# A change to a kernel

A Trainium2 kernel in raw Bass. Each change is traced through the code before it is run; then its result is given, and at the end why.

## The inputs

From the reference program:

~~~python
kernel_name = 'mk_hybrid_d4_jaxref_r8_b51f23'
~~~

The reference program's inputs, by name, type and shape:

~~~text
L0_attn_a_x: float32 [4, 1024, 128]
L0_attn_a_rms_w: float32 [128]
L0_attn_a_in_W: float32 [128, 512]
L0_attn_a_in_b: float32 [512]
L0_attn_a_conv_w: float32 [256, 4]
L0_attn_a_conv_b: float32 [256]
L0_attn_a_A_log: float32 [256, 16]
L0_attn_a_dbc_W: float32 [256, 48]
L0_attn_a_dbc_b: float32 [48]
L0_attn_a_dup_W: float32 [16, 256]
L0_attn_a_dup_b: float32 [256]
L0_attn_a_out_W: float32 [256, 128]
L0_attn_a_out_b: float32 [128]
L0_attn_b_W_attn: float32 [128, 384]
L0_attn_b_W_proj: float32 [128, 128]
L0_ffn_w_up: float32 [512, 128]
L0_ffn_w_down: float32 [128, 512]
L1_attn_a_wq: float32 [128, 128]
L1_attn_a_bq: float32 [128]
L1_attn_a_wk: float32 [128, 128]
L1_attn_a_bk: float32 [128]
L1_attn_a_wv: float32 [128, 128]
L1_attn_a_bv: float32 [128]
L1_attn_a_wo: float32 [128, 128]
L1_attn_a_bo: float32 [128]
L1_attn_b_Wq: float32 [128, 128]
L1_attn_b_bq: float32 [128]
L1_attn_b_Wk: float32 [128, 128]
L1_attn_b_bk: float32 [128]
L1_attn_b_Wv: float32 [128, 128]
L1_attn_b_bv: float32 [128]
L1_attn_b_Wo: float32 [128, 128]
L1_attn_b_bo: float32 [128]
L1_ffn_router_w: float32 [8, 128]
L1_ffn_expert_fc: float32 [8, 128, 512]
L1_ffn_expert_proj: float32 [8, 128, 512]
L2_attn_a_attn_W: float32 [128, 384]
L2_attn_a_attn_b: float32 [384]
L2_attn_a_out_W: float32 [128, 128]
L2_attn_a_out_b: float32 [128]
L2_attn_b_in_proj_w: float32 [800, 128]
L2_attn_b_conv_w: float32 [512, 4]
L2_attn_b_conv_b: float32 [512]
L2_attn_b_dt_bias: float32 [32]
L2_attn_b_A_log: float32 [32]
L2_attn_b_ln_w: float32 [256]
L2_attn_b_out_proj_w: float32 [128, 256]
L2_ffn_W1: float32 [512, 128]
L2_ffn_b1: float32 [512]
L2_ffn_W2: float32 [128, 512]
L2_ffn_b2: float32 [128]
L3_attn_a_Win: float32 [128, 128]
L3_attn_a_b_in: float32 [128]
L3_attn_a_Wg: float32 [128, 128]
L3_attn_a_bg: float32 [128]
L3_attn_a_Wout: float32 [128, 128]
L3_attn_a_bout: float32 [128]
L3_attn_a_convw: float32 [128, 3]
L3_attn_a_convb: float32 [128]
L3_attn_a_A: float32 [128, 16]
L3_attn_a_Wb: float32 [128, 16]
L3_attn_a_bb: float32 [16]
L3_attn_a_Wc: float32 [128, 16]
L3_attn_a_bc: float32 [16]
L3_attn_a_Wdt: float32 [128, 128]
L3_attn_a_bdt: float32 [128]
L3_attn_b_Wq: float32 [128, 64]
L3_attn_b_Wk: float32 [128, 16]
L3_attn_b_Wv: float32 [128, 32]
L3_attn_b_Wp: float32 [128, 128]
L3_attn_b_bp: float32 [128]
L3_ffn_w1_w: float32 [512, 128]
L3_ffn_w1_s: float32 [512]
L3_ffn_w2_w: float32 [512, 128]
L3_ffn_w2_s: float32 [512]
L3_ffn_h1_w: float32 [512, 512]
L3_ffn_h1_s: float32 [512]
L3_ffn_h2_w: float32 [512, 512]
L3_ffn_h2_s: float32 [512]
L3_ffn_w3_w: float32 [128, 512]
L3_ffn_w3_s: float32 [128]
~~~

## The kernel

This version passes the check below. Parts that the changes do not touch are left out, as marked.

~~~python
from contextlib import ExitStack, contextmanager
import numpy as np
import concourse.bass as bass
from concourse import mybir
ALU = mybir.AluOpType
ACT = mybir.ActivationFunctionType
AX = mybir.AxisListType
F32 = mybir.dt.float32
BF16 = mybir.dt.bfloat16
I32 = mybir.dt.int32
U32 = mybir.dt.uint32
ds = bass.ds
LAYERS = list(range(16))
P = 128
B, S, D = 4, 1024, 128
T = B * S
NT = 512
TILES = T // NT
NTOK = T // P
# ... lines 20 to 27 left out
        def sb(name, shape, dt=F32):
            return ctx.enter_context(nc.sbuf_tensor(f"{tag}_{name}", shape, dt))
        def ps(name, shape):
            return ctx.enter_context(nc.psum_tensor(f"{tag}_ps_{name}", shape, F32))
# ... lines 32 to 41 left out
        sb = lambda n, s, d=F32: ctx.enter_context(nc.sbuf_tensor(n, s, d))
        self.x = sb("x_res", [P, T])
        self.xn = sb("x_norm", [P, T])
        self.ident = sb("ident", [P, P])
# ... lines 46 to 55 left out
def load_consts(net):
    nc = net.nc
    with stage(nc, "init") as (sb, ps, sem):
        loaded = sem("loaded")
        with nc.Block() as block:
            @block.sync
            def _(sp):
                sp.dma_start(net.x[:, :], net.dram["x"]).then_inc(loaded, 16)
                sp.dma_start(net.ident[:, :], net.dram["ident"]).then_inc(loaded, 16)
# ... lines 65 to 74 left out
def store_out(net, out):
    nc = net.nc
    with stage(nc, "fin") as (sb, ps, sem):
        stored = sem("stored")
        with nc.Block() as block:
            @block.sync
            def _(sp):
                sp.dma_start(out, net.x[:, :]).then_inc(stored, 16)
                sp.wait_ge(stored, 16)
def layer_norm(net, tag, rms=None, loads=()):
    nc = net.nc
    x, xn = net.x, net.xn
    R = 4
# ... lines 88 to 180 left out
def ternary_ffn(net, tag, wup, wdn, rms_in, floor, b1=None, b2=None):
    nc, x, xn = net.nc, net.x, net.xn
    FC = 4
    NW = P * FC * P
    with stage(nc, tag) as (sb, ps, sem):
# ... lines 186 to 193 left out
        wt = [sb("q_up", [P, FC * P]), sb("q_down", [P, FC * P])]
# ... lines 195 to 200 left out
        y = sb("down", [P, T])
        msq = sb("mean_sq", [P, T]) if rms_in else None
        pw = ps("weight_sum", [P, NT])
        ph = ps("up", [P, 2, 2, NT])
        py = ps("down_acc", [P, 2, NT])
# ... lines 206 to 212 left out
        with nc.Block() as block:
            def down(pe, i, p):
                pe.wait_ge(gelu_done, 4 * i + 2 * p + 4)
                pe.wait_ge(dn_free, 2 * i + p + 1)
                for k in range(FC):
                    mm = nc.tensor.matmul(py[:, p, :], wt[1][:, k * P:(k + 1) * P], g[:, p, k, :],
                                          start=(k == 0), stop=(k == FC - 1))
                mm.then_inc(dn_ready, 1)
                if rms_in:
                    pe.wait_ge(ss_ready, 2 * i + p + 1)
                    nc.tensor.matmul(pm[:, :], net.ones[:, :], ssum[:, :], start=True, stop=True).then_inc(dn_ready, 1)
# ... lines 224 to 243 left out
            def _(act):
# ... lines 245 to 258 left out
                if rms_in:
# ... lines 260 to 262 left out
                    for k, (func, more) in enumerate(steps):
                        for q in range(4):
# ... lines 265 to 268 left out
                            part = msq[:, q * 2 * NT:(q + 1) * 2 * NT]
                            nc.scalar.activation(part, part, func, **more).then_inc(tail_a, 1)
            @block.vector
            def _(dve):
# ... lines 273 to 284 left out
                for m in range(2):
# ... lines 286 to 292 left out
                    nc.vector.tensor_tensor(wt[m][:, :], wt[m][:, :], w[m][:, :], ALU.subtract).then_inc(chain, 1)
                    n += 1
                    dve.wait_ge(chain, n)
                    nc.vector.tensor_tensor(wt[m][:, :], w[m][:, :], wt[m][:, :], ALU.add).then_inc(chain, 1)
# ... lines 297 to 305 left out
                with dve.Fori(0, TILES // 2) as i:
                    for p in range(2):
                        tok = ds((2 * i + p) * NT, NT)
                        if rms_in:
# ... lines 310 to 319 left out
                            nc.vector.tensor_copy(y[:, tok], py[:, p, :]).then_inc(x_ready, 1)
# ... lines 321 to 330 left out
                if rms_in:
                    for q in range(4):
                        part = slice(q * 2 * NT, (q + 1) * 2 * NT)
                        dve.wait_ge(tail_a, 12 + q + 1)
                        nc.vector.tensor_tensor(y[:, part], y[:, part], msq[:, part], ALU.mult).then_inc(tail_b, 1)
                    for q in range(4):
                        part = slice(q * 2 * NT, (q + 1) * 2 * NT)
                        dve.wait_ge(tail_b, q + 1)
                        nc.vector.tensor_tensor(x[:, part], x[:, part], y[:, part], ALU.add)
HEADS = 16
GROUPS = B * HEADS // 4
KT = S // P
PAIRS = ((0, 0), (0, 1), (0, 2), (1, 0), (1, 1), (2, 0))
AHEAD = 8
DECAY_SPAN = 384
def attention(net, tag, w, dq, scale, rope=False, alibi=False, decay=False, bias=False, out_bias=False):
    nc = net.nc
    r0 = 6 * dq + (9 if alibi else 0)
    parts = {n: nc.dram_tensor(f"{tag}_{n}_rows", (B * HEADS * 6 * dq, S), BF16, kind="Internal").ap() for n in "qk"}
# ... lines 350 to 352 left out
    with stage(nc, tag) as (sb, ps, sem):
        v = sb("v", [P, GROUPS, KT, 4, 9])
        qs, ks = ([sb(f"{n}_rows_sb{u}", [P, 2, S], BF16) for u in range(3)] for n in "qk")
# ... lines 356 to 361 left out
        def load_stack(sp, n):
            u = n % 3
            for n_, dst in (("q", qs[u]), ("k", ks[u])):
                src = parts[n_][n * 24 * dq:(n + 1) * 24 * dq, :].rearrange("(p i r) t -> i r p t", p=2, i=2)
                for i in range(2):
                    sp.dma_start(dst[64 * i:64 * i + 6 * dq, :, :], src[i]).then_inc(stack_in[u], 16)
            for i in range(2):
                sp.dma_start(qs[u][64 * i + r0:64 * i + r0 + 3, :, :],
                             net.dram["zero_rows"][:, 0:2, :]).then_inc(stack_in[u], 16)
                if alibi:
                    lines = net.dram["alibi_q"][n * 9:(n + 1) * 9].rearrange("r (p i) t -> i r p t", p=2)
                    sp.dma_start(qs[u][64 * i + 6 * dq:64 * i + r0, :, :], lines[i]).then_inc(stack_in[u], 16)
# ... lines 374 to 391 left out
def attn_project(net, tag, w, dq, rope, bias, decay, parts, v, qs, ks, load_stack, load_consts_):
    nc, xn, dram = net.nc, net.xn, net.dram
    R = HEADS * dq
    with stage(nc, tag + "_proj") as (sb, ps, sem):
# ... lines 396 to 409 left out
        part = sb("parts", [P, 2, 3, T], BF16)
        pq = ps("qk", [P, 4, NT])
        pv = ps("v", [P, 2, NT])
        mm_ready, mm_free, v_ready, v_free = (sem(n) for n in ("mm", "mm_free", "v_mm", "v_free"))
        val, hi, rest, mid, low, made, stored, t_free = (sem(n) for n in (
            "value", "hi", "rest", "mid", "low", "made", "stored", "t_free"))
        first_stored, rows_clear = sem("first_batch_stored"), sem("rows_clear")
        NW = len(ws)
        with nc.Block() as block:
            @block.sync
            def _(sp):
                sp.wait_ge(rows_clear, 6)
                load_consts_(sp)
                for b in range(B):
# ... lines 424 to 434 stand in the diff
                            load_stack(sp, n)
                sp.wait_ge(stored, 16 * 12 * (B - 1))
            @block.tensor
            def _(pe):
                with pe.Fori(0, TILES) as i:
# ... lines 440 to 493 left out
            def _(act):
                def first(b, m):
                    h, j = m // 2, m % 2
                    act.wait_ge(val, 4 * b + m + 1)
                    nc.scalar.activation(part[0:R, j, 0, ds(b * S + h * NT, NT)], t1[0:R, j, h, :],
                                         ACT.Copy).then_inc(hi, 1)
                def second(b, m):
                    h, j = m // 2, m % 2
# ... lines 502 to 513 stand in the diff
                for rows in (qs[2], ks[2]):
                    nc.gpsimd.memset(rows[:, :, :], 0.0).then_inc(rows_clear, 1)
                def remain(b, m):
                    h, j = m // 2, m % 2
                    pool.wait_ge(hi, 4 * b + m + 1)
                    nc.gpsimd.tensor_tensor(t1[0:R, j, h, :], t1[0:R, j, h, :], part[0:R, j, 0, ds(b * S + h * NT, NT)],
                                            ALU.subtract).then_inc(rest, 1)
                def third(b, m):
# ... lines 522 to 524 left out
                    nc.gpsimd.tensor_tensor(part[0:R, j, 2, tok], t1[0:R, j, h, :], part[0:R, j, 1, tok],
                                            ALU.subtract).then_inc(low, 1)
                with pool.Fori(0, B) as b:
                    for m in range(4):
                        remain(b, m)
                        if m:
                            third(b, m - 1)
                            pool.wait_ge(low, 4 * b + m)
                            pool.sem_inc(t_free, 1)
                    third(b, 3)
                    pool.wait_ge(low, 4 * b + 4)
                    pool.sem_inc(t_free, 1)
def attn_core(net, tag, w, dq, r0, scale, alibi, decay, out_bias, v, qs, ks, heads_out, sums, rsums, consts, c_in,
# ... lines 538 to 566 left out
    with stage(nc, tag + "_core") as (sb, ps, sem):
# ... lines 568 to 572 left out
        mpart = sb("max_parts", [32, 3, P], BF16)
# ... lines 574 to 580 left out
        packed = sb("inverse", [P, B, HEADS * S // P])
# ... lines 582 to 588 left out
        s_in, r_out, r_in = ([sem(f"{n}{b}") for b in range(B)] for n in ("sums_in", "inverse_out", "heads_in"))
        a_ready, a_free = sem("scores_a"), sem("scores_a_taken")
        b_ready, b_free = sem("scores_b"), sem("exp_done")
        m_chain, nm_ready, mp_ready, m_in = (sem(n) for n in ("max_chain", "neg_max", "max_parts", "max_rows_in"))
        acc_out, pv_done = sem("acc_out"), sem("pv_done")
        cut = sem("diagonal_cut")
        o_stored, dec_ready, z_ready = [sem(f"out_stored{u}") for u in range(2)], sem("decayed"), sem("acc_zeroed")
# ... lines 596 to 613 stand in the diff
                        sp.dma_start(heads_out[n * 32 + 8 * j:n * 32 + 8 * j + 8, :],
                                     oev[32 * j:32 * j + 8, n % 2, :]).then_inc(o_stored[n % 2], 16)
                        sp.dma_start(sums[n * 4 + j:n * 4 + j + 1, :],
# ... lines 617 to 624 left out
                def heads_back(b, h):
# ... lines 626 to 628 left out
                    sp.dma_start(r[0:8 * h, b, :], src.to_broadcast((h, P // HEADS, S))).then_inc(r_in[b], 16)
# ... lines 630 to 657 left out
            def _(pe):
# ... lines 659 to 679 left out
                def unit_a(e):
                    n, k = ORDER_A[e]
                    slot = pa[e % 2]
# ... lines 683 to 687 left out
                    if k == NA:
                        pe.wait_ge(nm_ready, n + 1)
                        nc.tensor.transpose(slot[0:32, 0, 0:P], nm[:, n % 2, :, :, :].rearrange("p i h k -> p (i h k)"),
                                            net.ident[:, :]).then_inc(a_ready, 1)
# ... lines 692 to 750 left out
                for n in range(GROUPS):
# ... lines 752 to 757 left out
                    pe.wait_ge(m_in, MIN * (n + 1))
# ... lines 759 to 828 left out
            def _(dve):
                nc.vector.memset(acc[:, :], 0.0).then_inc(z_ready, 1)
                nc.vector.memset(wo_last[:, :], 0.0).then_inc(w_clear, 1)
                def invert(b, h):
                    dve.wait_ge(s_in[b], 16)
                    nc.vector.reciprocal(packed[0:8 * h, b, :], packed[0:8 * h, b, :]).then_inc(inverted, 1)
                def scale_heads(t):
                    b, c = t // 2, t % 2 * NT
                    rows = slice(0, P if b < B - 1 else 96)
# ... lines 838 to 840 left out
                def late(e, kind, t):
# ... lines 842 to 848 left out
                    tok = slice(t * NT, (t + 1) * NT)
                    if out_bias:
                        nc.vector.scalar_tensor_tensor(x[:, tok], from_, bo[:, 0:1], x[:, tok],
# ... lines 852 to 857 stand in the diff
                    n, k = ORDER_A[e]
                    qt, p, c = UNITS_A[k]
                    to = nm[:, n % 2, :, p, qt] if qt < 4 else mc[:, n % 2, c, :, p, qt - 4]
# ... lines 861 to 869 left out
                def max_parts(e):
# ... lines 871 to 873 left out
                    if n:
                        dve.wait_ge(m_in, MIN * n)
                    nc.vector.tensor_copy(mpart[:, 0, :], t).then_inc(m_chain, 1)
                    dve.wait_ge(m_chain, 2 * n + 1)
                    nc.vector.tensor_tensor(mrest[:, :], t, mpart[:, 0, :], ALU.subtract).then_inc(a_free, 1)
                    dve.wait_ge(a_free, e + 1)
                    nc.vector.tensor_copy(mpart[:, 1, :], mrest[:, :]).then_inc(m_chain, 1)
                    dve.wait_ge(m_chain, 2 * n + 2)
                    nc.vector.tensor_tensor(mpart[:, 2, :], mrest[:, :], mpart[:, 1, :], ALU.subtract).then_inc(mp_ready, 1)
                for e in range(len(ORDER_A)):
                    n, k = ORDER_A[e]
                    if n in (6, 10, 14) and k == NA // 2:
                        invert(n // 4 - 1, HEADS)
                    if (n, k) == (GROUPS, 0):
# ... lines 888 to 894 stand in the diff
                        max_parts(e)
                    else:
# ... lines 897 to 906 stand in the diff
    yrow = nc.dram_tensor(f"{tag}_y_rows", (T, D), F32, kind="Internal").ap()
# ... lines 908 to 915 stand in the diff
        experts_route(net, tag + "_route", turn, fcon, bcon, at, owner, xrow)
        experts_slots(net, tag + "_slots", w, at, owner, xrow, yrow)
def experts_route(net, tag, turn, fcon, bcon, at, owner, xrow):
    nc, xn = net.nc, net.xn
    E, G = EXPERTS, 3
    NG = -(-NTOK // G)
    RING = 4
    with stage(nc, tag) as (sb, ps, sem):
        tok = sb("token_rows", [P, NTOK, P + E])
        rank = sb("rank", [P, NTOK, E])
        top = sb("top", [P, 2, NTOK, 1])
        eq = sb("is_top", [P, NTOK, E])
# ... lines 928 to 934 stand in the diff
        passed = sb("passed", [P, SLOTS])
        before = sb("tile_counts", [P, E, NTOK])
        place = sb("place", [P, E, NTOK])
        posf = sb("position_sum", [P, NTOK])
# ... lines 939 to 957 stand in the diff
        chain, hot_ready, sums_ready, tiles_copied, subhot_ready, lane_ready, tile_ready, rowhot_ready, found_ready = (
            sem(n) for n in ("chain", "hot", "sums", "tile_counts", "sub_hot", "lane_weighted", "tile_weighted",
                             "row_hot", "tokens"))
        with nc.Block() as block:
            @block.sync
            def _(sp):
                for g in range(NG):
# ... lines 965 to 968 left out
                    lo, hi = G * g, min(G * g + G, NTOK)
                    sp.dma_start(xrow[lo * P:hi * P, :].rearrange("(m p) d -> p m d", p=P),
                                 tok[:, lo:hi, 0:P]).then_inc(stored, 16)
                sp.wait_ge(stored, 16 * NG)
# ... lines 973 to 999 left out
            def _(act):
# ... lines 1001 to 1007 left out
                nc.scalar.copy(before[:, :, 1:NTOK], sums[:, 2, 0, :, 0:NTOK - 1]).then_inc(tiles_copied, 1)
                act.wait_ge(subhot_ready, 1)
                nc.scalar.activation(weight[:, :, 1, :], subhot[:, :, :], ACT.Copy, scale=lane).then_inc(lane_ready, 1)
            @block.vector
            def _(dve):
# ... lines 1013 to 1024 left out
                logits = tok[:, :, P:P + E]
                wide = lambda t: t.to_broadcast((P, NTOK, E))
# ... lines 1027 to 1032 left out
                nc.vector.tensor_reduce(top[:, 1, :, 0], eq[:, :, :], AX.X, ALU.max).then_inc(chain, 1)
                dve.wait_ge(chain, 4)
                nc.vector.tensor_tensor(hot[:, :, :].rearrange("p e m -> p m e"), eq[:, :, :], wide(top[:, 1, :, :]),
                                        ALU.is_equal).then_inc(hot_ready, 1)
# ... lines 1037 to 1043 stand in the diff
                dve.wait_ge(chain, 7)
                nc.vector.tensor_tensor_scan(first[:, 0, :], net.ones[:, 0:E + 1], need[:, :], 0.0, ALU.mult,
                                             ALU.add).then_inc(chain, 1)
                dve.wait_ge(chain, 8)
                nc.vector.tensor_scalar(before[:, :, 0], first[:, 0, 0:E], float(SLOT), None, ALU.mult).then_inc(chain, 1)
                dve.wait_ge(chain, 9)
                dve.wait_ge(tiles_copied, 1)
                nc.vector.tensor_tensor_scan(place[:, :, :].rearrange("p e m -> p (e m)"), again,
# ... lines 1052 to 1059 left out
                                        ALU.add).then_inc(chain, 1)
                dve.wait_ge(chain, 13)
                nc.vector.tensor_copy(pos[:, :], posf[:, :]).then_inc(chain, 1)
                dve.wait_ge(chain, 14)
# ... lines 1064 to 1071 stand in the diff
                    some = slice(8 * q, 8 * q + 8)
                    nc.vector.tensor_tensor(rowhot[:, some, :], row[:, some, :].to_broadcast((P, 8, P)),
                                            iota_row.rearrange("p (o c) -> p o c", o=1).to_broadcast((P, 8, P)),
                                            ALU.is_equal).then_inc(rowhot_ready, 1)
                    if q == 0:
                        dve.wait_ge(subhot_ready, 1)
                        nc.vector.tensor_tensor(weight[:, :, 0, :], subhot[:, :, :],
                                                tile_no.rearrange("p (m c) -> p m c", m=NTOK),
                                                ALU.mult).then_inc(tile_ready, 1)
                nc.vector.tensor_tensor(ended[:, :, :], first[:, :, 1:E + 1].to_broadcast((P, SLOTS, E)),
                                        slot_no.rearrange("p (j e) -> p j e", e=E), ALU.is_le).then_inc(chain, 1)
# ... lines 1083 to 1085 left out
                nc.vector.tensor_scalar(owner[:, :], passed[:, :], float(E - 1), None, ALU.min)
                dve.wait_ge(found_ready, 1)
                nc.vector.tensor_scalar(high[:, :], found[:, 0, :], float(P), float(T), ALU.mult,
                                        ALU.add).then_inc(chain, 1)
                dve.wait_ge(chain, 19)
# ... lines 1091 to 1108 stand in the diff
        scattered = [sem(f"scattered{n}") for n in range(YR)]
        loaded = [sem(f"weights{n}") for n in range(WR)]
        returned = [sem(f"returned{n}") for n in range(TILES)]
# ... lines 1112 to 1118 stand in the diff
                for j in range(SLOTS):
                    e = sp.value_load(owner[0:1, j:j + 1], min_val=0, max_val=EXPERTS - 1)
                    if j >= WR:
                        sp.wait_ge(py_ready, j - WR + 1)
# ... lines 1123 to 1151 stand in the diff
                    if j >= AHEAD:
                        scatter(j - AHEAD)
# ... lines 1154 to 1199 stand in the diff
            def _(act):
                def relu(j):
# ... lines 1202 to 1225 stand in the diff
                        x_in(j + 1)
                    dve.wait_ge(relu_done, j + 1)
                    if j >= 2:
                        dve.wait_ge(py_ready, j - 1)
                    nc.vector.tensor_tensor(h[:, j % 2, :, :], r[:, j % 2, :, :], r[:, j % 2, :, :],
# ... lines 1231 to 1237 stand in the diff
    with stage(nc, tag) as (sb, ps, sem):
        w12 = [sb("w1", [P, HC * P]), sb("w2", [P, HC * P])]
        wh = [sb("h1", [P, HC, HC * P]), sb("h2", [P, HC, HC * P])]
        w3 = sb("w3", [P, HC, P])
# ... lines 1242 to 1245 left out
        h0 = sb("gated", [P, HC, T])
        with stage(nc, tag + "_gate") as (sb2, ps2, sem2):
# ... lines 1248 to 1250 left out
            with nc.Block() as block:
                @block.tensor
                def _(pe):
                    with pe.Fori(0, TILES) as i:
                        for k in range(HC):
                            pe.wait_ge(done, HC * i + k + 1)
# ... lines 1257 to 1261 left out
                def _(act):
                    nc.scalar.preload_act_table_set("silu_and_others")
                    with act.Fori(0, TILES) as i:
                        for k in range(HC):
                            act.wait_ge(ready, HC * i + k + 1)
                            act.wait_ge(done, HC * i + k + 1)
# ... lines 1268 to 1270 left out
                def _(dve):
                    dve.sem_inc(done, 2)
                    with dve.Fori(0, TILES) as i:
                        for k in range(HC):
                            dve.wait_ge(silu, HC * i + k + 1)
# ... lines 1276 to 1280 left out
        py = ps("out", [P, 2, NT])
# ... lines 1282 to 1443 left out
def ssm_delta(net, tag, H, low_rank, a_is_log, xs, delta, bcp, dtb, dbb, acol, w_dbc, w_dt):
    nc = net.nc
    with stage(nc, tag + "_dt") as (sb, ps, sem):
# ... lines 1447 to 1456 left out
        stored, paced = sem("parts_stored"), sem("paced")
        d_ready, mx_done, abs_done, exp_done, log_done, delta_done, a_ready = (sem(n) for n in (
            "delta_product", "delta_biased", "abs", "exp", "log", "delta", "a_exp"))
        with nc.Block() as block:
# ... lines 1461 to 1478 left out
            def _(act):
                nc.scalar.preload_act_table_set("natural_log_exp_and_others")
                act.sem_inc(low_done, 2)
                act.sem_inc(stored, 2)
# ... lines 1483 to 1485 left out
                with act.Fori(0, TILES // 2) as i:
                    for p in range(2):
# ... lines 1488 to 1490 left out
                        act.wait_ge(stored, t + 1)
                        nc.scalar.activation(hi[0:96, p, :], z[0:96, p, :], ACT.Copy).then_inc(hi_done, 1)
                    for p in range(2):
# ... lines 1494 to 1500 left out
                        nc.scalar.activation(bcp[32:64, ds(t * NT, NT)], mid[32:64, p, :], ACT.Copy).then_inc(stored, 1)
# ... lines 1502 to 1555 left out
    R, RS = 2, 4
# ... lines 1557 to 1663 left out
def ssm_output(net, tag, H, y, gate, w_out, bout, residual):
    nc, x, xn = net.nc, net.x, net.xn
    with stage(nc, tag + "_out") as (sb, ps, sem):
        py = ps("proj", [P, 2, NT])
# ... lines 1668 to 1804 left out
def ssd_steps(net, tag, dt, e_cs, e_out, e_all, csp):
    nc, dram = net.nc, net.dram
    W = UNITS * SSD_HEADS
    flat = lambda t: t[:, :, :].rearrange("p u h -> p (u h)")
    with stage(nc, tag + "_dt") as (sb, ps, sem):
# ... lines 1810 to 1822 left out
        part = sem("parts")
        with nc.Block() as block:
            @block.sync
            def _(sp):
                sp.dma_start(tri[:, :], dram["triangle"]).then_inc(loaded, 16)
                sp.dma_start(last[:, :], dram["last_row"]).then_inc(loaded, 16)
                sp.dma_start(arow[:, 0, :], dram["d2_alog"].to_broadcast((P, SSD_HEADS))).then_inc(loaded, 16)
                sp.dma_start(widen[:, :, :], dram["head_to_channels"]).then_inc(loaded, 16)
            @block.scalar
            def _(act):
                nc.scalar.preload_act_table_set("natural_log_exp_and_others")
                act.wait_ge(loaded, 64)
                nc.scalar.activation(t1[:, :], flat(dt), ACT.Abs).then_inc(c, 1)
# ... lines 1836 to 1841 left out
                nc.scalar.activation(flat(e_all), t2[:, :], ACT.Exp).then_inc(c, 1)
                nc.scalar.activation(flat(e_out), t3[:, :], ACT.Exp).then_inc(c, 1)
# ... lines 1844 to 1847 left out
            def _(dve):
                nc.vector.memset(csp[96:P, :], 0.0)
                dve.wait_ge(c, 4)
                nc.vector.scalar_tensor_tensor(flat(dt), flat(dt), 0.0, t3[:, :], ALU.max, ALU.add).then_inc(c, 1)
# ... lines 1852 to 1856 left out
                nc.vector.tensor_copy(flat(cs), pc[:, :]).then_inc(taken, 1)
# ... lines 1858 to 1861 left out
                nc.vector.tensor_tensor(t3[:, :], t2[:, :], flat(cs), ALU.subtract).then_inc(c, 1)
                for m in range(TILES):
                    tok = slice(m * NT, (m + 1) * NT)
                    dve.wait_ge(turned, m + 1)
                    nc.vector.tensor_copy(csp[0:32, tok], pt[:, m % 2, :]).then_inc(part, 1)
                    dve.wait_ge(part, 4 * m + 1)
                    nc.vector.tensor_tensor(rest[:, m % 2, :], pt[:, m % 2, :], csp[0:32, tok],
                                            ALU.subtract).then_inc(part, 1)
                    dve.wait_ge(part, 4 * m + 2)
                    nc.vector.tensor_copy(csp[32:64, tok], rest[:, m % 2, :]).then_inc(part, 1)
                    dve.wait_ge(part, 4 * m + 3)
                    nc.vector.tensor_copy(t1[0:32, 0:NT], csp[32:64, tok]).then_inc(part, 1)
                    dve.wait_ge(part, 4 * m + 4)
# ... lines 1875 to 1905 left out
def ssd_chunks(net, tag, xbc, dt, e_cs, e_out, e_all, csp, DI):
# ... lines 1907 to 1911 left out
    with stage(nc, tag + "_chunks") as (sb, ps, sem):
# ... lines 1913 to 1924 left out
        py, po, pst = ps("y_diag", [P, 2, P]), ps("y_off", [P, 2, P]), ps("state", [P, DI])
# ... lines 1926 to 1931 left out
        with nc.Block() as block:
# ... lines 1933 to 1939 left out
            def _(pe):
# ... lines 1941 to 1976 left out
                for u in range(UNITS):
                    p, c = u % 2, u % CPS
                    if c:
# ... lines 1980 to 1982 left out
                        flat = state[:, :, :].rearrange("p h e -> p (h e)")
# ... lines 1984 to 2012 left out
            def _(dve):
# ... lines 2014 to 2035 left out
                def one(u):
                    p, b, c = u % 2, u // CPS, u % CPS
                    def mix(g):
# ... lines 2039 to 2041 left out
                        nc.vector.tensor_tensor(dec[:, g, :, :], dec[:, g, :, :],
                                                gs[:, p, :, :].to_broadcast((P, HG, P)), ALU.mult).then_inc(m_done, 1)
# ... lines 2044 to 2077 left out
def ssd_output(net, tag, xbc, zs, w_out, lnw, DI):
    nc, x = net.nc, net.x
    with stage(nc, tag + "_out") as (sb, ps, sem):
# ... lines 2081 to 2093 left out
        with nc.Block() as block:
# ... lines 2095 to 2147 left out
            def _(dve):
# ... lines 2149 to 2156 left out
                def gate(t):
                    dve.wait_ge(r_done, t + 1)
                    nc.vector.tensor_tensor(yn[:, t % 2, :, :], cen[:, t % 2, :, :],
                                            rstd[:, t % 2, :, :].to_broadcast((P, 2, NT)), ALU.mult).then_inc(n_done, 1)
# ... lines 2161 to 2180 left out
        net = Net(nc, ctx, dram)
# ... lines 2182 to 2212 left out
def thirds(a):
    bf = mybir.dt.np(BF16)
    hi = a.astype(bf)
    mid = (a - hi.astype(np.float32)).astype(bf)
    low = (a - hi.astype(np.float32) - mid.astype(np.float32)).astype(bf)
    return np.stack([hi, mid, low])
def shape_constants():
    bf = mybir.dt.np(BF16)
# ... lines 2221 to 2223 left out
    freq = (1.0 / 10000.0 ** ((d // 2 * 2).astype(f) / 8)).astype(f)
    theta = pos[None] * freq[:, None]
    sign = np.where(d % 2 == 0, -1.0, 1.0).astype(f)[:, None]
    rope = np.stack([np.cos(theta), np.sin(theta) * sign], 1).astype(f)
    i = np.arange(P)
    mask_q = np.where(i[:, None] < i[None], NEG, 0.0).astype(bf)
    nums = np.linspace(0.0, 1.0, 241).astype(f)
    vals = np.concatenate([np.ones(15, f), 1.0 - nums ** f(1.0 / np.e)]).astype(f)
    dist = np.clip(np.arange(DECAY_SPAN)[None] - i[:, None], 0, 255)
    slopes = (2.0 ** (-8.0 * np.arange(1, HEADS + 1) / HEADS)).astype(f)
    sl = np.broadcast_to(thirds(slopes)[:, :, None], (3, HEADS, S))
    nq = thirds(-(slopes[:, None] * pos[None]))
    aq = np.concatenate([sl, sl, nq]).reshape(9, 4, 4, S).transpose(1, 0, 2, 3)
    hi, lo = np.floor(pos / 8) * 8, pos % 8
# ... lines 2238 to 2246 stand in the diff
            spread[32 * part + n, n] = 1.0
    widen = np.zeros((P, 2, P), bf)
    for part in range(3):
        for n in range(32):
            widen[32 * part + n, n // 16, n % 16 * 8:(n % 16 + 1) * 8] = 1.0
    ones9 = np.zeros((P, 9), f)
    ones9[:, 8] = 1.0
    return {
        "ident": np.eye(P, dtype=f), "rope": rope, "mask_q": mask_q, "mask_k": mask_q.T, "ident_bf": np.eye(P, dtype=f).astype(bf),
        "decay": vals[dist], "ones9": ones9, "ones_rows": np.ones((3, 4, S), bf), "zero_rows": np.zeros((3, 4, S), bf),
        "alibi_q": np.tile(aq, (4, 1, 1, 1)).reshape(GROUPS * 9, 4, S), "alibi_k": ak, "moe_const": moe, "moe_const_bf": moe_bf, "bc_spread": spread, "neg_pick": -spread[:, :, 0],
        "head_to_channels": widen, "sum_spread": (i[:, None] == i[None] // 32 * 32 + 8).astype(f),
        "triangle": (i[:, None] <= i[None]).astype(f), "last_row": np.broadcast_to((i == P - 1)[:, None], (P, P)).astype(f),
    }
def attention_layouts(i):
    row, one = (lambda v: v.reshape(1, -1)), (lambda v: v.reshape(-1, 1))
# ... lines 2263 to 2281 left out
def ffn_layouts(i):
    col = lambda v: v.reshape(-1, P).T
# ... lines 2284 to 2298 left out
        for at, n in ((0, "bin"), (4, "cvb"), (6, "dtb"), (8, "dbb"), (9, "rms"), (10, "bout")):
# ... lines 2300 to 2341 left out
def layouts(i):
    col = lambda v: np.ascontiguousarray(v.reshape(-1, P).T)
# ... lines 2344 to 2364 left out
~~~

## The check

Each version is built for the chip and then run in the instruction-level simulator with its race detector on. The run must end, and the outputs must be finite and agree with the reference within bounds. A version can fail by a data race, a semaphore race, a deadlock, NaN or inf, wrong values, a read of memory that it has not written, or a refusal by the build. The simulator fills memory that was never written with NaN and refuses most reads of bytes that still belong to an earlier tile.

## Change 1, to the kernel above

~~~diff
--- before.py
+++ after.py
@@ -424,11 +424,10 @@
                     sp.wait_ge(hi, 4 * (b + 1))
                     sp.wait_ge(mid, 4 * (b + 1))
                     sp.wait_ge(low, 4 * (b + 1))
-                    for j, n in enumerate("qk"):
-                        for slot in range(6):
-                            sp.dma_start(parts[n].rearrange("(b h s d) t -> b s h d t", b=B, s=6, d=dq)[b, slot],
-                                         part[0:R, j, PAIRS[slot][j], b * S:(b + 1) * S]
-                                         ).then_inc(stored if b else first_stored, 16)
+                    for slot in range(6):
+                        sp.dma_start(parts["q"].rearrange("(b h s d) t -> b s h d t", b=B, s=6, d=dq)[b, slot],
+                                     part[0:R, 0, PAIRS[slot][0], b * S:(b + 1) * S]
+                                     ).then_inc(stored if b else first_stored, 16)
                     if b == 0:
                         sp.wait_ge(first_stored, 16 * 12)
                         for n in range(3):
@@ -502,12 +501,21 @@
                     act.wait_ge(rest, 4 * b + m + 1)
                     nc.scalar.activation(part[0:R, j, 1, ds(b * S + h * NT, NT)], t1[0:R, j, h, :],
                                          ACT.Copy).then_inc(mid, 1)
-                with act.Fori(0, B) as b:
+                def store_k(b):
+                    act.wait_ge(low, 4 * b + 4)
+                    for slot in range(6):
+                        act.dma_start(parts["k"].rearrange("(b h s d) t -> b s h d t", b=B, s=6, d=dq)[b, slot],
+                                      part[0:R, 1, PAIRS[slot][1], b * S:(b + 1) * S]
+                                      ).then_inc(stored if b else first_stored, 16)
+                for b in range(B):
                     for m in range(4):
                         first(b, m)
                         if m:
                             second(b, m - 1)
+                        if b and m == 1:
+                            store_k(b - 1)
                     second(b, 3)
+                store_k(B - 1)
             @block.gpsimd
             def _(pool):
                 pool.sem_inc(t_free, 4)
@@ -596,18 +604,16 @@
         NST = 16 * (6 + (2 if alibi else 0))
         WIN = 16 * (7 if out_bias else 6)
         CIN = 16 * (6 + 6 + (6 if alibi else 0) + (2 if decay else 0))
-        MIN = 16 * 6
+        MIN = 16 * 3
         with nc.Block() as block:
             @block.sync
             def _(sp):
                 def max_rows(n):
                     u = n % 3
                     sp.wait_ge(mp_ready, n + 1)
-                    for i in range(2):
-                        for e in range(3):
-                            row = 64 * i + r0 + e
-                            sp.dma_start(qs[u][row:row + 1, :, :].rearrange("o p (k q) -> o (p k) q", q=P),
-                                         mpart[16 * i:16 * i + 16, e, :]).then_inc(m_in, 16)
+                    for e in range(3):
+                        sp.dma_start(qs[u][r0 + e:r0 + e + 65:64, :, :].rearrange("i p (k q) -> i (p k) q", q=P),
+                                     mpart[:, e, :]).then_inc(m_in, 16)
                 def output(n):
                     sp.wait_ge(acc_out, 2 * n + 2)
                     for j in range(4):
@@ -852,6 +858,8 @@
                                                        ALU.add, ALU.add).then_inc(a_free, 1)
                     else:
                         nc.vector.tensor_tensor(x[:, tok], from_, x[:, tok], ALU.add).then_inc(a_free, 1)
+                    if t == 3:
+                        invert(B - 1, 12)
                     if t + 2 < TILES:
                         scale_heads(t + 2)
                 def chunk_max(e):
@@ -888,7 +896,6 @@
                         dve.wait_ge(w_in, WIN)
                         scale_heads(0)
                         scale_heads(1)
-                        invert(B - 1, 12)
                     if n == GROUPS:
                         late(e, *LATE[k])
                     elif k == NA:
@@ -897,10 +904,9 @@
                         chunk_max(e)
 EXPERTS = 8
 HC = 4
-SLOT = 2 * P
+SLOT = P
 SLOTS = (T - EXPERTS) // SLOT + EXPERTS
-SUBS = 2 * SLOTS
-MOE_CONST = P + EXPERTS * NTOK // 2 + SLOTS * EXPERTS + EXPERTS * NTOK + 1
+MOE_CONST = P + EXPERTS * NTOK + SLOTS * EXPERTS + EXPERTS * NTOK + 1
 def experts_ffn(net, tag, w):
     nc, x, xn, dram = net.nc, net.x, net.xn, net.dram
     xrow = nc.dram_tensor(f"{tag}_x_rows", (T, D), F32, kind="Internal").ap()
@@ -908,8 +914,8 @@
     with stage(nc, tag) as (sb, ps, sem):
         turn = sb("identity_router", [P, P + EXPERTS])
         fcon = sb("route_constants", [P, MOE_CONST])
-        bcon = sb("route_constants_bf16", [P, P + NTOK * SUBS], BF16)
-        at = sb("slot_tokens", [P, SUBS], U32)
+        bcon = sb("route_constants_bf16", [P, P + NTOK * SLOTS], BF16)
+        at = sb("slot_tokens", [P, SLOTS], U32)
         owner = sb("slot_expert", [P, SLOTS], I32)
         layer_norm(net, tag + "_ln", loads=[(turn[:, 0:P], dram["ident"]), (turn[:, P:], dram[w["router"]]),
                                             (fcon[:, :], dram["moe_const"]), (bcon[:, :], dram["moe_const_bf"])])
@@ -928,7 +934,7 @@
         hot = sb("expert_hot", [P, E, NTOK], BF16)
         onesb = sb("ones_bf16", [P, P], BF16)
         count = sb("count", [P, E, 1])
-        above = sb("above", [P, E, NTOK // 2])
+        above = sb("above", [P, E, NTOK])
         need = sb("slots_needed", [P, E + 1])
         first = sb("first_slot", [P, 1, E + 1])
         ended = sb("ended", [P, SLOTS, E])
@@ -939,19 +945,19 @@
         pos = sb("position", [P, NTOK], I32)
         sub = sb("position_sub", [P, NTOK, 1], I32)
         row = sb("position_row", [P, NTOK, 1], I32)
-        subhot = sb("sub_hot", [P, NTOK, SUBS], BF16)
-        weight = sb("sub_weighted", [P, NTOK, 2, SUBS], BF16)
+        subhot = sb("sub_hot", [P, NTOK, SLOTS], BF16)
+        weight = sb("sub_weighted", [P, NTOK, 2, SLOTS], BF16)
         rowhot = sb("row_hot", [P, NTOK, P], BF16)
-        high = sb("high_part", [P, SUBS])
+        high = sb("high_part", [P, SLOTS])
         turned = ps("rows", [P, RING, NT])
         sums = ps("sums", [P, 3, 2, E, NTOK])
-        found = ps("tokens", [P, 2, SUBS])
+        found = ps("tokens", [P, 2, SLOTS])
         col = lambda a, n: fcon[:, a:a + n]
         iota_row = col(0, P)
-        grid = col(P, E * NTOK // 2)
-        slot_no = col(P + E * NTOK // 2, SLOTS * E)
-        again = col(P + E * NTOK // 2 + SLOTS * E, E * NTOK)
-        lane = col(P + E * NTOK // 2 + SLOTS * E + E * NTOK, 1)
+        grid = col(P, E * NTOK)
+        slot_no = col(P + E * NTOK, SLOTS * E)
+        again = col(P + E * NTOK + SLOTS * E, E * NTOK)
+        lane = col(P + E * NTOK + SLOTS * E + E * NTOK, 1)
         triangle = bcon[:, 0:P]
         tile_no = bcon[:, P:]
         rows_ready, act_copied, dve_copied, stored = (sem(n) for n in ("rows", "act_copied", "dve_copied", "stored"))
@@ -1037,7 +1043,7 @@
                 dve.wait_ge(sums_ready, 1)
                 nc.vector.tensor_reduce(count[:, :, 0], sums[:, 1, 0, :, :], AX.X, ALU.add).then_inc(chain, 1)
                 dve.wait_ge(chain, 5)
-                nc.vector.tensor_tensor(above[:, :, :], count[:, :, :].to_broadcast((P, E, NTOK // 2)),
+                nc.vector.tensor_tensor(above[:, :, :], count[:, :, :].to_broadcast((P, E, NTOK)),
                                         grid.rearrange("p (e k) -> p e k", e=E), ALU.is_gt).then_inc(chain, 1)
                 dve.wait_ge(chain, 6)
                 nc.vector.tensor_reduce(need[:, 1:E + 1], above[:, :, :], AX.X, ALU.add).then_inc(chain, 1)
@@ -1064,8 +1070,8 @@
                 nc.vector.tensor_scalar(sub[:, :, 0], pos[:, :], 7, None, ALU.arith_shift_right).then_inc(chain, 1)
                 nc.vector.tensor_scalar(row[:, :, 0], pos[:, :], P - 1, None, ALU.bitwise_and).then_inc(chain, 1)
                 dve.wait_ge(chain, 15)
-                nc.vector.tensor_tensor(subhot[:, :, :], sub[:, :, :].to_broadcast((P, NTOK, SUBS)),
-                                        iota_row[:, 0:SUBS].rearrange("p (o c) -> p o c", o=1).to_broadcast((P, NTOK, SUBS)),
+                nc.vector.tensor_tensor(subhot[:, :, :], sub[:, :, :].to_broadcast((P, NTOK, SLOTS)),
+                                        iota_row[:, 0:SLOTS].rearrange("p (o c) -> p o c", o=1).to_broadcast((P, NTOK, SLOTS)),
                                         ALU.is_equal).then_inc(subhot_ready, 1)
                 dve.wait_ge(chain, 16)
                 for q in range(4):
@@ -1091,18 +1097,18 @@
                 nc.vector.tensor_tensor(at[:, :], found[:, 1, :], high[:, :], ALU.add)
 def experts_slots(net, tag, w, at, owner, xrow, yrow):
     nc, x, dram = net.nc, net.x, net.dram
-    XR, YR, WR = 4, 3, 3
-    AHEAD = 3
+    XR, YR, WR = 8, 4, 8
+    AHEAD = 6
     with stage(nc, tag) as (sb, ps, sem):
-        xg = sb("gathered", [P, XR, 2, P])
+        xg = sb("gathered", [P, XR, P])
         wt = sb("weights", [P, WR, 2 * HC * P])
         xt = sb("slot_x", [P, 2, SLOT])
         r = sb("relu", [P, 2, HC, SLOT])
         h = sb("hidden", [P, 2, HC, SLOT])
-        yr = sb("y_rows", [P, YR, 2, P])
+        yr = sb("y_rows", [P, YR, P])
         back = sb("y_tokens", [P, NTOK, P])
-        px = ps("turned_x", [P, NT])
-        pu = ps("up", [P, 2, HC, SLOT])
+        px = [ps(f"turned_x{n}", [P, NT]) for n in range(2)]
+        pu = ps("up", [P, 4, HC, SLOT])
         py = [ps(f"down{n}", [P, NT]) for n in range(2)]
         cleared = sem("cleared")
         gathered = [sem(f"gathered{n}") for n in range(XR)]
@@ -1112,7 +1118,7 @@
         px_ready, xt_ready, up_ready, relu_done, h_ready, py_ready, yr_ready, back_ready, added = (
             sem(n) for n in ("turned_x", "slot_x", "up", "relu", "hidden", "down", "y_rows",
                              "turned_back", "added"))
-        bank = lambda t: pu[:, t // 2 % 2, t % 2 * 2:t % 2 * 2 + 2, :]
+        bank = lambda t: pu[:, t % 4, :, :]
         with nc.Block() as block:
             @block.sync
             def _(sp):
@@ -1123,29 +1129,25 @@
                     sp.dma_start(wt[:, j % WR, :], dram[w["both"]][ds(e, 1), :, :].rearrange("o p f -> (o p) f")
                                  ).then_inc(loaded[j % WR], 16)
                 for n in range(YR):
-                    sp.wait_ge(scattered[n], 32 * len(range(n, SLOTS, YR)))
+                    sp.wait_ge(scattered[n], 16 * len(range(n, SLOTS, YR)))
                 for t in range(TILES):
                     sp.dma_start(back[:, 4 * t:4 * t + 4, :],
                                  yrow[t * NT:(t + 1) * NT, :].rearrange("(m p) d -> p m d", p=P)).then_inc(returned[t], 16)
             @block.gpsimd
             def _(pool):
-                nc.gpsimd.memset(xg[:, :, :, :], 0.0).then_inc(cleared, 1)
+                nc.gpsimd.memset(xg[:, :, :], 0.0).then_inc(cleared, 1)
                 pool.wait_ge(cleared, 1)
                 def gather(j):
                     if j >= XR:
                         pool.wait_ge(px_ready, j - XR + 1)
-                    for i in range(2):
-                        a = 2 * j + i
-                        nc.gpsimd.indirect_dma_start(xg[:, j % XR, i, :], None, xrow[:, :],
-                                                     bass.IndirectOffsetOnAxis(ap=at[:, a:a + 1], axis=0),
-                                                     bounds_check=T - 1, oob_is_err=False).then_inc(gathered[j % XR], 16)
+                    nc.gpsimd.indirect_dma_start(xg[:, j % XR, :], None, xrow[:, :],
+                                                 bass.IndirectOffsetOnAxis(ap=at[:, j:j + 1], axis=0),
+                                                 bounds_check=T - 1, oob_is_err=False).then_inc(gathered[j % XR], 16)
                 def scatter(j):
                     pool.wait_ge(yr_ready, j + 1)
-                    for i in range(2):
-                        a = 2 * j + i
-                        nc.gpsimd.indirect_dma_start(yrow[:, :], bass.IndirectOffsetOnAxis(ap=at[:, a:a + 1], axis=0),
-                                                     yr[:, j % YR, i, :], None,
-                                                     bounds_check=T - 1, oob_is_err=False).then_inc(scattered[j % YR], 16)
+                    nc.gpsimd.indirect_dma_start(yrow[:, :], bass.IndirectOffsetOnAxis(ap=at[:, j:j + 1], axis=0),
+                                                 yr[:, j % YR, :], None,
+                                                 bounds_check=T - 1, oob_is_err=False).then_inc(scattered[j % YR], 16)
                 for j in range(SLOTS + AHEAD):
                     if j < SLOTS:
                         gather(j)
@@ -1154,46 +1156,42 @@
             @block.tensor
             def _(pe):
                 def turn_in(j):
-                    pe.wait_ge(gathered[j % XR], 32 * (j // XR + 1))
-                    if j:
-                        pe.wait_ge(xt_ready, j)
-                    for i in range(2):
-                        mm = nc.tensor.transpose(px[:, i * P:(i + 1) * P], xg[:, j % XR, i, :], net.ident[:, :])
-                    mm.then_inc(px_ready, 1)
+                    pe.wait_ge(gathered[j % XR], 16 * (j // XR + 1))
+                    if j >= 2:
+                        pe.wait_ge(xt_ready, j - 1)
+                    nc.tensor.transpose(px[j % 2][:, 0:P], xg[:, j % XR, :], net.ident[:, :]).then_inc(px_ready, 1)
                 def up(j):
                     pe.wait_ge(loaded[j % WR], 16 * (j // WR + 1))
                     pe.wait_ge(xt_ready, j + 1)
-                    if j >= 2:
-                        pe.wait_ge(relu_done, j - 1)
+                    if j >= 4:
+                        pe.wait_ge(relu_done, j - 3)
                     for k in range(HC):
-                        mm = nc.tensor.matmul(pu[:, j % 2, k, :], wt[:, j % WR, k * P:(k + 1) * P], xt[:, j % 2, :],
+                        mm = nc.tensor.matmul(pu[:, j % 4, k, :], wt[:, j % WR, k * P:(k + 1) * P], xt[:, j % 2, :],
                                               start=True, stop=True)
                     mm.then_inc(up_ready, 1)
                 def down(j):
                     pe.wait_ge(h_ready, j + 1)
                     if j >= 2:
                         pe.wait_ge(yr_ready, j - 1)
-                    for i in range(2):
-                        for k in range(HC):
-                            mm = nc.tensor.matmul(py[j % 2][:, i * P:(i + 1) * P], h[:, j % 2, k, i * P:(i + 1) * P],
-                                                  wt[:, j % WR, (HC + k) * P:(HC + k + 1) * P],
-                                                  start=(k == 0), stop=(k == HC - 1))
+                    for k in range(HC):
+                        mm = nc.tensor.matmul(py[j % 2][:, 0:P], h[:, j % 2, k, :], wt[:, j % WR, (HC + k) * P:(HC + k + 1) * P],
+                                              start=(k == 0), stop=(k == HC - 1))
                     mm.then_inc(py_ready, 1)
                 turn_in(0)
-                for j in range(SLOTS + 1):
+                for j in range(SLOTS + 2):
                     if j + 1 < SLOTS:
                         turn_in(j + 1)
                     if j < SLOTS:
                         up(j)
-                    if j >= 1:
-                        down(j - 1)
+                    if j >= 2:
+                        down(j - 2)
                 pe.wait_ge(relu_done, SLOTS)
                 for t in range(TILES):
                     pe.wait_ge(returned[t], 16)
                     if t >= 4:
                         pe.wait_ge(added, t - 3)
                     for i in range(4):
-                        mm = nc.tensor.transpose(bank(t)[:, i // 2, i % 2 * P:(i % 2 + 1) * P], back[:, 4 * t + i, :],
+                        mm = nc.tensor.transpose(bank(t)[:, i, :], back[:, 4 * t + i, :],
                                                  net.ident[:, :])
                     mm.then_inc(back_ready, 1)
             @block.scalar
@@ -1202,24 +1200,24 @@
                     act.wait_ge(up_ready, j + 1)
                     if j >= 2:
                         act.wait_ge(h_ready, j - 1)
-                    nc.scalar.activation(r[:, j % 2, :, :], pu[:, j % 2, :, :], ACT.Relu).then_inc(relu_done, 1)
+                    nc.scalar.activation(r[:, j % 2, :, :], pu[:, j % 4, :, :], ACT.Relu).then_inc(relu_done, 1)
                 def y_rows(j):
                     act.wait_ge(py_ready, j + 1)
                     if j >= YR:
-                        act.wait_ge(scattered[j % YR], 32 * (j // YR))
-                    nc.scalar.copy(yr[:, j % YR, :, :], py[j % 2][:, 0:SLOT].rearrange("p (i c) -> p i c", i=2)).then_inc(yr_ready, 1)
-                for j in range(SLOTS + 1):
+                        act.wait_ge(scattered[j % YR], 16 * (j // YR))
+                    nc.scalar.copy(yr[:, j % YR, :], py[j % 2][:, 0:P]).then_inc(yr_ready, 1)
+                for j in range(SLOTS + 2):
                     if j < SLOTS:
                         relu(j)
-                    if j >= 1:
-                        y_rows(j - 1)
+                    if j >= 2:
+                        y_rows(j - 2)
             @block.vector
             def _(dve):
                 def x_in(j):
                     dve.wait_ge(px_ready, j + 1)
                     if j >= 2:
                         dve.wait_ge(up_ready, j - 1)
-                    nc.vector.tensor_copy(xt[:, j % 2, :], px[:, 0:SLOT]).then_inc(xt_ready, 1)
+                    nc.vector.tensor_copy(xt[:, j % 2, :], px[j % 2][:, 0:P]).then_inc(xt_ready, 1)
                 x_in(0)
                 for j in range(SLOTS):
                     if j + 1 < SLOTS:
@@ -1231,7 +1229,7 @@
                                             ALU.mult).then_inc(h_ready, 1)
                 for t in range(TILES):
                     dve.wait_ge(back_ready, t + 1)
-                    some = x[:, t * NT:(t + 1) * NT].rearrange("p (a c) -> p a c", a=2)
+                    some = x[:, t * NT:(t + 1) * NT].rearrange("p (a c) -> p a c", a=4)
                     nc.vector.tensor_tensor(some, bank(t), some, ALU.add).then_inc(added, 1)
 def gated_ffn(net, tag):
     nc, x, xn, dram = net.nc, net.x, net.xn, net.dram
@@ -2238,9 +2236,9 @@
     ak = np.broadcast_to(np.stack([hi] * 3 + [lo] * 3 + [np.ones(S, f)] * 3)[:, None], (9, 4, S)).astype(bf)
     flat = lambda a: np.broadcast_to(a.reshape(1, -1), (P, a.size)).astype(f)
     moe = np.concatenate([
-        flat(np.arange(P)), flat(np.tile(np.arange(NTOK // 2) * SLOT, (EXPERTS, 1))),
+        flat(np.arange(P)), flat(np.tile(np.arange(NTOK) * SLOT, (EXPERTS, 1))),
         flat(np.repeat(np.arange(SLOTS), EXPERTS)), flat(np.tile(np.arange(NTOK) > 0, (EXPERTS, 1))), i[:, None].astype(f)], 1)
-    moe_bf = np.concatenate([(i[:, None] < i[None]).astype(f), flat(np.repeat(np.arange(NTOK) - NTOK, SUBS))], 1).astype(bf)
+    moe_bf = np.concatenate([(i[:, None] < i[None]).astype(f), flat(np.repeat(np.arange(NTOK) - NTOK, SLOTS))], 1).astype(bf)
     spread = np.zeros((P, 32, P), bf)
     for part in range(3):
         for n in range(32):
~~~

### Trace

1. The diff, hunk by hunk.
- Projection, sync: only the six "q" stores per batch remain.
- Projection, scalar: `act.Fori` becomes a Python loop, and `store_k(b)` issues six "k" stores on the scalar queue, on `first_stored` or `stored`.
- Core: `MIN` goes from 96 to 48; `max_rows` writes two partitions, 64 apart, per DMA.
- Core, vector: `invert(B - 1, 12)` moves from the start of the late phase into `late`, at t == 3.
- Experts: `SLOT` 128, `SUBS` gone, constants resized, and `at`, `above`, `subhot`, `weight`, `high`, `found` reshaped.
- `experts_slots`: XR 8, YR 4, WR 8, AHEAD 6; `px` two banks, `pu` four; `down` and `y_rows` lag by two.
- Host: `moe` and `moe_bf` follow.

2. Do the k stores read finished data? `store_k(0)` waits `low` >= 4. Low number 4 is Pool's `third(0, 3)`, which comes after `remain(0, 3)`, and that waited `hi` >= 4. `third` reads `part[..., 1, ...]`; its own wait stands in left-out lines 522 to 524 and is not touched. Pool's pieces of batch 0 are complete at that count because each `third` carries its own `low` increment. The DMA reads j = 1 with `PAIRS[slot][1]`, as the removed loop did. Each batch has its own columns of `part`, so no later write lands there.

3. Do the counts add up? Batch 0: 6 + 6 DMAs give 192 on `first_stored`, and the sync wait is `16 * 12`. Batches 1 to 3: 36 DMAs give 576 on `stored`, and the last wait is 16 * 12 * 3 = 576. Two queues feed each semaphore, but each wait asks for the whole total, so no partial mixture can satisfy it. The skill's DMA page allows plain copies from ACT as well as SP.

4. Can the new wait stall? At b = 1, m = 1 the scalar queue has issued `first(1,0)`, `first(1,1)`, `second(1,0)`, then waits `low` >= 4. Pool needs `hi` and `mid` up to 4 for that, given by `first(0, 3)` and `second(0, 3)` earlier on the queue. Sync holds at `first_stored` meanwhile; Pool's printed loop waits on nothing from sync. After the loop, `store_k(3)` waits `low` >= 16, which needs `second(3, 3)`, already issued. The cycle does not exist in the printed lines.

5. Is the strided max-row write right? Destination `qs[u][r0 + e:r0 + e + 65:64, :, :]` gives partitions r0 + e and r0 + e + 64. With dq = 8 and alibi, r0 = 57 and the end index for e = 2 is 124, within 128. Shape after the rearrange is [2, 16, 128]; p steps 1024 and k steps 128, so (p k) merges into one step. The source is [32, 128] in the order partition = 16 i + (p k), the same pairing as the old `16 * i:16 * i + 16`. Partitions are stepped in dim 0 only, which is what the Trainium skill's page on DMA requires of an SBUF side. A source of different rank is no new case: the q stores pair [h, d, t] with [R, S].

6. `m_in`: three DMAs at 16 are 48 per group. PE waits `MIN * (n + 1)`, vector waits `MIN * n` before rewriting `mpart`, and sync issues group n only after `mp_ready` n + 1, which follows that vector wait. So no two groups mix on the semaphore.

7. Is the moved `invert` early enough? `scale_heads(t)` uses b = t // 2, so batch 3 first appears at t = 6, called from `late` at t = 4. The invert runs at t == 3, before `scale_heads(5)`, at the same indentation, so once. Until then tiles 2 to 5 use batches 1 and 2, inverted at n = 10 and 14. The sync order around `heads_back(3, ...)` is in lines 630 to 657, left out; a vector dependence on something sync issues after it cannot be ruled out from print.

8. Routing numbers. SLOTS = 4088 // 128 + 8 = 31 + 8 = 39. The worst need is at most (4096 + 8 * 127) / 128 = 39.9, so 39 suffice. `above` compares count with 0, 128, ..., 3968: 32 values, whose sum is the ceiling. `MOE_CONST` = 128 + 256 + 312 + 256 + 1 = 953, and the host concatenates the same widths in the same order. `bcon` has 128 + 32 * 39 = 1376 columns, matching `moe_bf`. `sub` = pos >> 7 is now the slot, at most 38, inside `iota_row[:, 0:39]`. An empty row gives found 0, `high` 4096, past `T - 1`, so the indirect DMA skips it. `found` is 312 bytes: one bank beside four for `turned` and three for `sums`, eight in all. The matmul into `found` stands in lines 973 to 999, left out; whether they name `SUBS` is not visible.

9. Space in `experts_slots`. PSUM: px 2 + pu 4 + py 2 = 8 banks, exactly full; `pu[:, j % 4, :, :]` is 512 fp32, one bank. SBUF: 4 + 32 + 1 + 4 + 4 + 2 + 16 = 63 KiB against 53 before. With 32 KiB for `x` and `xn` and under 10 KiB of tables, the 208 KiB are far off.

10. Ring guards. `xg`: gather(8) waits `px_ready` >= 1, transpose 0. `wt`: load 8 waits `py_ready` >= 1, down(0), the last reader. `yr`: y_rows(4) waits `scattered[0]` >= 16. `px`: turn_in(2) waits `xt_ready` >= 1. `pu`: up(4) waits `relu_done` >= 1. `py`: down(2) waits `yr_ready` >= 1. `h`: vector trip 2 waits `py_ready` >= 1. `xt`: x_in(2) waits `up_ready` >= 1. `r`: relu(2) waits `h_ready` >= 1. Each names the exact last user.

11. Does the lag of two deadlock? PE trip j: turn_in(j+1) needs `xt_ready` j, up(j) needs j + 1 (x_in(j), vector trip j-1), down(j-2) needs `h_ready` j - 1 (vector trip j-2). Vector trip j needs turn_in(j+1) and down(j-2), both of PE trip j, and relu(j), which follows up(j) of that trip. So of the vector trips, PE trip j leans on none later than j-1. Scalar trip j: relu(j), then y_rows(j-2), after PE trip j.
Pool at j = 20: gather(20) needs transpose 12, PE trip 11, whose predecessors include down(8), needing y_rows(6), needing scatter(2); scatters through 13 were issued. scatter(14) needs down(14), PE trip 16, needing gather(17), issued. Last trips: j = 39 and 40 run down(37) and down(38), and y_rows likewise. Pool runs to 44, scatter(38).

12. End counts: `range(n, 39, 4)` has 10, 10, 10, 9 members, matching scatters per semaphore. `bank(t)` is [128, 4, 128]; PE first waits `relu_done` 39, and for t >= 4 `added` t - 3. `some` with a=4 has the same shape. `down` accumulates four matmuls in one bank with start only at k = 0; the `up` matmuls each stand alone, so cleared bits hurt nothing.

13. Sync now makes 39 `value_load` calls where it made 23; how registers are released is not printed, and this stays open.

14. Weighing: nothing printed breaks order, shape or count. The riskiest new access is the k store from the scalar queue, closed by `act.wait_ge(low, 4 * b + 4)`. Remaining doubts are the builder's registers, the hidden sync order around the late invert, and the strided row write. The forecast is that the version passes.

Verdict before the run: it passes the check (chance of passing: 80 in 100).

### Result

The version passed the check.

## Why change 1 passed

A near version was refused by the build:

~~~text
AssertionError: Cannot rearrange SBTensorHandle or PSumTensorHandle across different partitions
  line 390, in attention: attn_core(net, tag, w, dq, r0, scale, alibi, decay, out_bias, v, qs, ks, heads_out, sums, rsums,
  line 609, in attn_core: @block.sync
  line 638, in _: max_rows(0)
  line 617, in max_rows: mpart[16 * i:16 * i + 16, :, :].rearrange("r e q -> e r q")).then_inc(m_in, 16)
~~~

From that version to this one:

~~~diff
--- before.py
+++ after.py
@@ -605,5 +605,5 @@
         WIN = 16 * (7 if out_bias else 6)
         CIN = 16 * (6 + 6 + (6 if alibi else 0) + (2 if decay else 0))
-        MIN = 16 * 2
+        MIN = 16 * 3
         with nc.Block() as block:
             @block.sync
@@ -612,8 +612,7 @@
                     u = n % 3
                     sp.wait_ge(mp_ready, n + 1)
-                    for i in range(2):
-                        row = 64 * i + r0
-                        sp.dma_start(qs[u][row:row + 3, :, :].rearrange("e p (k q) -> e (p k) q", q=P),
-                                     mpart[16 * i:16 * i + 16, :, :].rearrange("r e q -> e r q")).then_inc(m_in, 16)
+                    for e in range(3):
+                        sp.dma_start(qs[u][r0 + e:r0 + e + 65:64, :, :].rearrange("i p (k q) -> i (p k) q", q=P),
+                                     mpart[:, e, :]).then_inc(m_in, 16)
                 def output(n):
                     sp.wait_ge(acc_out, 2 * n + 2)
~~~

The place most easily broken is the batching of the max-row writes. The near version moved three rows in one DMA per half. The DRAM-free source `mpart[16 * i:16 * i + 16, :, :]` keeps r on partitions, so matching a destination led by e needed `.rearrange("r e q -> e r q")`. That moves the partition dimension r out of first place. The builder's message states the deciding rule: "Cannot rearrange SBTensorHandle or PSumTensorHandle across different partitions". Its trace names the `mpart` line inside `max_rows`, so no program was built.

This version batches the other way. For each e, `mpart[:, e, :]` needs no rearrange: its 32 partitions stay in front. The destination `qs[u][r0 + e:r0 + e + 65:64, :, :].rearrange("i p (k q) -> i (p k) q", q=P)` leaves i first and regroups only free dimensions. Element order agrees: source partition 16i + (8p + k) goes to row r0 + e + 64i, column block (p, k), as the old per-half loop had it. The Trainium skill's DMA page supports the same layout: an SBUF-side pattern takes its partition from dim 0 alone.

On a chip. No chip run of this version is shown, and a pass in the simulator leaves that open.

The trace in hindsight. The forecast was right. Step 5 decided it: two destination rows 64 apart, partitions in dim 0, the same pairing as before. It argued from the skill's DMA rule and did not state the builder's ban on moving the partition dimension in a rearrange, nor that the source has none.

Recounting gives the same 39 slots, 953 constants and 63 KiB against 53.

Steps 2, 7 and 8 touch left-out lines: the wait in `third`, the sync order near `heads_back`, and the matmul into `found`. The pass settles those, step 13's registers and the strided row write, as far as the checker sees.

To carry over. When several small SBUF DMAs are merged into one, check that every rearrange on an SBUF operand leaves its partition dimension first and alone; here batching over the row step i of the destination did, and batching over e by transposing the source did not.
